# A change to a kernel

A Trainium2 kernel in raw Bass. Each change is traced through the code before it is run; then its result is given, and at the end why.

## The inputs

From the reference program:

~~~python
kernel_name = 'mk_macaron_d2_jaxref_r8_98ced8'
~~~

The reference program's inputs, by name, type and shape:

~~~text
L0_attn_x: float32 [2, 1024, 128]
L0_attn_W_attn: float32 [128, 384]
L0_attn_b_attn: float32 [384]
L0_attn_W_proj: float32 [128, 128]
L0_attn_b_proj: float32 [128]
L0_ffn_gate_w: float32 [8, 128]
L0_ffn_gate_bias: float32 [8]
L0_ffn_w1: float32 [8, 256, 128]
L0_ffn_w2: float32 [8, 128, 256]
L0_ffn_w3: float32 [8, 256, 128]
L0_ffn_sw1: float32 [256, 128]
L0_ffn_sw2: float32 [128, 256]
L0_ffn_sw3: float32 [256, 128]
L1_attn_Wq: float32 [128, 128]
L1_attn_bq: float32 [128]
L1_attn_Wk: float32 [128, 128]
L1_attn_bk: float32 [128]
L1_attn_Wv: float32 [128, 128]
L1_attn_bv: float32 [128]
L1_attn_Wo: float32 [128, 128]
L1_attn_bo: float32 [128]
L1_attn_rel_bias: float32 [32, 16]
L1_attn_W1: float32 [128, 128]
L1_attn_b1: float32 [128]
L1_attn_W2: float32 [128, 128]
L1_attn_b2: float32 [128]
L1_ffn_attn_norm_w: float32 [128]
L1_ffn_ffn_norm_w: float32 [128]
L1_ffn_qkv_w: float32 [128, 1536]
L1_ffn_qkv_b: float32 [1536]
L1_ffn_proj_w: float32 [1024, 128]
L1_ffn_proj_b: float32 [128]
L1_ffn_attn_sink: float32 [16]
L1_ffn_gate_w: float32 [128, 32]
L1_ffn_gate_b: float32 [32]
L1_ffn_W_up: float32 [32, 128, 256]
L1_ffn_W_down: float32 [32, 128, 128]
~~~

## The kernel

This version passes the check below. Parts that the changes do not touch are left out, as marked.

~~~python
import numpy as np
import concourse.bass as bass
from concourse import mybir
from contextlib import ExitStack
F32 = mybir.dt.float32
F32R = mybir.dt.float32r
BF16 = mybir.dt.bfloat16
U32 = mybir.dt.uint32
ACT = mybir.ActivationFunctionType
ALU = mybir.AluOpType
AX = mybir.AxisListType.X
D = 128
B, L = 2, 1024
T = B * L
NC = 512
NCH = T // NC
NT = T // 128
EPS = 1e-5
MASKED = -1e30
def chunk(n, width=NC):
    return slice(n * width, (n + 1) * width)
class Phase:
    cleared = []
    def __init__(self, nc, tag):
        self.nc, self.tag = nc, tag
    def __enter__(self):
        self.stack, self.semaphores = ExitStack(), []
        return self
    def __exit__(self, *what):
        self.stack.__exit__(*what)
        if self.semaphores and what[0] is None:
            for semaphore in Phase.cleared:
                self.nc.release_semaphore(semaphore)
            for semaphore in self.semaphores:
                self.nc.gpsimd.sem_clear(semaphore)
            Phase.cleared = self.semaphores
    def sb(self, name, shape, dt=F32):
        return self.stack.enter_context(self.nc.sbuf_tensor(f"{self.tag}_{name}", shape, dt))
    def ps(self, name, shape=(128, NC), dt=F32):
        return self.stack.enter_context(self.nc.psum_tensor(f"{self.tag}_{name}", list(shape), dt))
    def sem(self, name):
        self.semaphores.append(self.nc.alloc_semaphore(f"{self.tag}_{name}"))
        return self.semaphores[-1]
    def block(self):
        return self.stack.enter_context(self.nc.Block())
class Early:
    def __init__(self, phase, dram, *names):
        self.dram, self.names = dram, names
        self.loaded = phase.sem("early_loaded")
        self.sbuf = {name: phase.sb(name, list(dram[name].shape)) for name in names}
    def load(self, sp):
        for name in self.names:
            sp.dma_start(self.sbuf[name][:], self.dram[name]).then_inc(self.loaded, 16)
    def wait(self, engine):
        engine.wait_ge(self.loaded, 16 * len(self.names))
    def __getitem__(self, name):
        return self.sbuf[name]
def load_constants(nc, dram, sbuf):
    with Phase(nc, "load") as p:
        loaded = p.sem("loaded")
        zeroed = p.sem("zeroed")
        block = p.block()
        @block.sync
        def _(sp):
            for name in sbuf:
                if name in dram:
                    sp.dma_start(sbuf[name][:], dram[name]).then_inc(loaded, 16)
            sp.wait_ge(loaded, 16 * sum(name in dram for name in sbuf))
        @block.gpsimd
        def _(pool):
            pool.memset(sbuf["zero_bf"][:], 0.0).then_inc(zeroed, 1)
            pool.memset(sbuf["mean_w"][:], 1.0 / D).then_inc(zeroed, 1)
            pool.wait_ge(zeroed, 2)
# ... lines 74 to 93 stand in the diff
        spread2_done = p.sem("spread2_done")
        diagonals2 = [p.sem(f"diagonals2{s}") for s in range(2)]
        block = p.block()
        x = dst if center else src
        per_chunk = NC // 128
        @block.sync
# ... lines 100 to 107 stand in the diff
                columns[:, chunk(n, per_chunk)].unsqueeze(2).to_broadcast([128, per_chunk, 128]),
                ALU.mult).then_inc(done[n % 2], 1)
        @block.gpsimd
# ... lines 111 to 187 stand in the diff
                                             op1=ALU.mult).then_inc(scaled2, 1)
                    dve.wait_ge(scaled2, n + 1)
                dve.wait_ge(spread_done, n + 1)
                if weight is None:
                    dve.tensor_tensor(dst[:, chunk(n)], x[:, chunk(n)], spread[n][:],
                                      ALU.mult).then_inc(scaled, 1)
                else:
# ... lines 195 to 200 stand in the diff
        logits = p.ps("logits", [128, NT, E])
        turned = [p.ps(f"turned{n}") for n in range(NCH)]
        three = [128, NT, E]
        biased, scores, hit = p.sb("biased", three), p.sb("scores", three), p.sb("hit", three)
        combine = p.sb("combine", three)
        col, total = p.sb("col", [128, NT]), p.sb("total", [128, NT])
        top, place = p.sb("top", [128, NT, 8]), p.sb("place", [128, NT, 8], U32)
        placef, picked = p.sb("placef", [128, NT, 8]), p.sb("picked", [128, NT, 8])
        combine_T, ones = p.sb("combine_T", [E, T]), p.sb("ones", [1, T])
        logits_done, vec, exp_done = p.sem("logits_done"), p.sem("vec"), p.sem("exp_done")
        combine_done, turned_done = p.sem("combine_done"), p.sem("turned_done")
        copied, stored, shifted = p.sem("copied"), p.sem("stored"), p.sem("shifted")
        ones_set = p.sem("ones_set")
        high_done, low_done = p.sem("high_done"), p.sem("low_done")
        block = p.block()
        def over_experts(t):
            return t.unsqueeze(2).to_broadcast([128, NT, E])
        def over_tiles(t):
            return t.unsqueeze(1).to_broadcast([128, NT, E])
        @block.tensor
        def _(pe):
            for t in range(NT):
                mm = pe.matmul(logits[:, t, :], h[:, chunk(t, 128)], gate[:, 0:E], start=True, stop=True)
            mm.then_inc(logits_done, 1)
            pe.wait_ge(combine_done, 1)
            for t in range(NT):
                mm = pe.transpose(turned[t // 4][0:E, chunk(t % 4, 128)], combine[:, t, :],
                                  sbuf["ident"][:])
                if t % 4 == 3:
                    mm.then_inc(turned_done, 1)
        @block.scalar
        def _(act):
            for n in range(NCH):
                act.activation(cut_h[0][:, chunk(n)], h[:, chunk(n)], ACT.Copy).then_inc(high_done, 1)
            act.wait_ge(shifted, 1)
            if softmax_first:
                act.activation(scores[:], biased[:], ACT.Exp).then_inc(exp_done, 1)
            else:
                act.activation(picked[:, :, 0:K], top[:, :, 0:K], ACT.Exp).then_inc(exp_done, 1)
            for n in range(NCH):
                act.wait_ge(turned_done, n + 1)
                act.activation(combine_T[:, chunk(n)], turned[n][0:E, :], ACT.Copy).then_inc(copied, 1)
        @block.vector
        def _(dve):
            count = [0]
            def done(instruction):
                count[0] += 1
                instruction.then_inc(vec, 1)
                dve.wait_ge(vec, count[0])
            dve.wait_ge(logits_done, 1)
            if softmax_first:
                done(dve.tensor_reduce(col[:], logits[:], AX, ALU.max))
                dve.tensor_tensor(biased[:], logits[:], over_experts(col[:]),
                                  ALU.subtract).then_inc(shifted, 1)
                dve.wait_ge(exp_done, 1)
                done(dve.tensor_reduce(total[:], scores[:], AX, ALU.add))
                done(dve.reciprocal(total[:], total[:]))
                done(dve.tensor_tensor(scores[:], scores[:], over_experts(total[:]), ALU.mult))
                done(dve.tensor_tensor(biased[:], scores[:], over_tiles(bias), ALU.add))
            else:
                done(dve.tensor_tensor(biased[:], logits[:], over_tiles(bias), ALU.add))
            for t in range(NT):
                count[0] += 1
                dve.max(top[:, t, :], biased[:, t, :]).then_inc(vec, 1)
            for t in range(NT):
                dve.wait_ge(vec, count[0])
                dve.max_index(place[:, t, :], top[:, t, :], biased[:, t, :]).then_inc(vec, 1)
            count[0] += NT
            dve.wait_ge(vec, count[0])
            done(dve.tensor_copy(placef[:], place[:]))
            if not softmax_first:
                done(dve.tensor_copy(col[:], top[:, :, 0]))
                dve.tensor_tensor(top[:, :, 0:K], top[:, :, 0:K],
                                  col[:].unsqueeze(2).to_broadcast([128, NT, K]),
                                  ALU.subtract).then_inc(shifted, 1)
                dve.wait_ge(exp_done, 1)
                done(dve.tensor_reduce(total[:], picked[:, :, 0:K], AX, ALU.add))
                done(dve.reciprocal(total[:], total[:]))
                done(dve.tensor_tensor(picked[:, :, 0:K], picked[:, :, 0:K],
                                       total[:].unsqueeze(2).to_broadcast([128, NT, K]), ALU.mult))
            for k in range(K):
                into = combine if k == 0 else hit
                done(dve.tensor_tensor(into[:], over_tiles(sbuf["iota"][:, 0:E]),
                                       over_experts(placef[:, :, k]), ALU.is_equal))
                weight = scores[:] if softmax_first else over_experts(picked[:, :, k])
                done(dve.tensor_tensor(into[:], into[:], weight, ALU.mult))
                if 0 < k < K - 1:
                    done(dve.tensor_tensor(combine[:], combine[:], hit[:], ALU.add))
            dve.tensor_tensor(combine[:], combine[:], hit[:], ALU.add).then_inc(combine_done, 1)
        @block.gpsimd
        def _(pool):
            pool.memset(ones[:], 1.0).then_inc(ones_set, 1)
            pool.wait_ge(ones_set, 1)
            for n in range(NCH):
# ... lines 295 to 297 left out
            pool.wait_ge(low_done, NCH)
        @block.sync
        def _(sp):
# ... lines 301 to 303 left out
            sp.wait_ge(copied, NCH)
# ... lines 305 to 308 left out
def experts(nc, tag, sbuf, cut_h, x, weights, combine_dram, halves, routed, shared, inner=None):
    steps = NCH * halves
    width, down_width = halves * 256, halves * 128
    pairs = routed // 2
    LEAD, SLOTS = 3, 4
    BY_POOL = 4
    CUT_AT, CUT_DOWN_AT = 0, 2
    with Phase(nc, tag) as p:
        y = [p.ps(f"y{n}") for n in range(NCH)]
        gate_up = [p.ps(f"gate_up{s}", [128, 2, NC]) for s in range(2)]
# ... lines 319 to 345 left out
        def cut_hidden(engine, it, j):
            s = j % SLOTS
            engine.wait_ge(high_done, it * (2 * steps) + j + 1)
            engine.tensor_tensor(low[s][:], hidden[s][:], high[s][:], ALU.subtract
                                 ).then_inc(low_done[j % BY_POOL == BY_POOL - 1], 1)
        def pair_steps(engine, step):
            looped = pairs if shared else pairs - 1
            with engine.Fori(0, looped) as it:
# ... lines 354 to 382 left out
        def _(pool):
# ... lines 384 to 393 left out
            def step(it, j, following):
                slot = (j // steps + 1) % 2
                if following is not None and j % steps == CUT_AT:
                    cut_weights(following, slot)
                if following is not None and j % steps == CUT_DOWN_AT:
# ... lines 399 to 405 left out
        def _(pe):
            pe.sem_inc(down_done, EXPERT_CREDIT)
            for n in range(NCH):
                pe.matmul(y[n][:], sbuf["zero_bf"][:, 0:128], sbuf["zero_bf"][:, :], start=True,
                          stop=False, skip_group_check=True)
            def up(it, j):
# ... lines 412 to 415 left out
                for which in range(2):
                    at = slice(half * 256 + which * 128, half * 256 + which * 128 + 128)
                    for part, (a, b) in enumerate([(w_high, h_high), (w_high, h_low), (w_low, h_high)]):
                        mm = pe.matmul(gate_up[j % 2][:, which, :], a[slot][:, at], b[:, chunk(n)],
                                       start=(part == 0), stop=(part == 2))
                mm.then_inc(gate_up_done, 1)
            def down(it, j):
# ... lines 423 to 429 left out
                for a, b in [(down_high, high), (down_low, high), (down_high, low)]:
                    mm = pe.matmul(y[n][:], a[slot][:, chunk(half, 128)], b[j % SLOTS][:], start=False,
                                   stop=False, skip_group_check=True)
                mm.then_inc(down_done, 1)
# ... lines 434 to 442 left out
        def _(act):
# ... lines 444 to 454 left out
            def step(it, j, following):
# ... lines 456 to 460 left out
                if following is not None and j % steps == CUT_AT:
                    cut_weights(*at)
                if following is not None and j % steps == CUT_DOWN_AT:
# ... lines 464 to 470 left out
        def _(dve):
            dve.sem_inc(product_done, STEP_CREDIT)
            dve.sem_inc(hidden_done, EXPERT_CREDIT)
            if inner is not None:
                dve.scalar_tensor_tensor(out=x[:], in0=inner[:], scalar=0.5, in1=x[:], op0=ALU.mult,
                                         op1=ALU.add).then_inc(inner_added, 1)
            def step(it, j, following):
# ... lines 478 to 480 left out
                dve.tensor_tensor(hidden[s][:], gate_up[j % 2][:, 1, :], gated[s][:],
                                  ALU.mult).then_inc(product_done, 1)
# ... lines 483 to 487 left out
                dve.tensor_tensor(hidden[s][:], hidden[s][:], share[slot][:, chunk(n)],
                                  ALU.mult).then_inc(hidden_done, 1)
            pair_steps(dve, step)
            if inner is not None:
                dve.wait_ge(inner_added, 1)
            dve.wait_ge(down_done, total * steps + EXPERT_CREDIT)
            for n in range(NCH):
                dve.scalar_tensor_tensor(out=x[:, chunk(n)], in0=y[n][:], scalar=0.5,
                                         in1=x[:, chunk(n)], op0=ALU.mult,
                                         op1=ALU.add).then_inc(x_done, 1)
            dve.wait_ge(x_done, NCH)
HEADS, KV, DH = 16, 4, 64
REP = HEADS // KV
WINDOW = 128
def window_qkv(nc, tag, h, q, k, v, early):
    ROT, BLOCKS, W_SLOTS = 3, 10, 3
    V_AT = BLOCKS * 256
    with Phase(nc, tag) as p:
        acc = [p.ps(f"acc{s}", [128, 2, NC]) for s in range(ROT)]
        v_acc = [p.ps(f"v_acc{s}", [128, KV * DH]) for s in range(2)]
        w, cos, sin = early["win_qkv_w"], early["win_cos"], early["win_sin"]
        bias, v_bias = early["win_qk_b"], early["win_v_b"]
# ... lines 510 to 522 left out
        items = [(m, n) for m in range(BLOCKS) for n in range(NCH)]
# ... lines 524 to 527 left out
        def _(sp):
            for m in range(2):
                sp.wait_ge(rotated, NCH * (m + 1))
# ... lines 531 to 538 left out
        def _(pe):
            early.wait(pe)
            for t in range(NT):
# ... lines 542 to 545 left out
            pe.wait_ge(h_low_done, NCH)
            for i, (m, n) in enumerate(items):
# ... lines 548 to 551 left out
                for which in range(2):
                    for part, (a, b) in enumerate([(w_high, h_high), (w_high, h_low), (w_low, h_high)]):
                        mm = pe.matmul(acc[i % ROT][:, which, :], a[m % W_SLOTS][:, chunk(which, 128)],
                                       b[:, chunk(n)], start=(part == 0), stop=(part == 2))
                mm.then_inc(acc_done, 1)
        @block.scalar
        def _(act):
            for n in range(NCH):
                act.activation(h_high[:, chunk(n)], h[:, chunk(n)], ACT.Copy).then_inc(h_high_done, 1)
            early.wait(act)
            for m in range(BLOCKS):
                if m >= W_SLOTS:
                    act.wait_ge(acc_done, (m - W_SLOTS + 1) * NCH)
# ... lines 565 to 567 left out
        def _(dve):
# ... lines 569 to 572 left out
            for n in range(NCH):
# ... lines 574 to 577 left out
            for t in range(NT):
                dve.wait_ge(v_done, t + 1)
                dve.tensor_tensor(v[:, t + 1, :], v_acc[t % 2][:], v_bias[:], ALU.add).then_inc(v_copied, 1)
                if t >= NT - W_SLOTS:
                    cut(t - (NT - W_SLOTS))
            for i, (m, n) in enumerate(items):
# ... lines 584 to 587 left out
                for which, (into, factor, done) in enumerate(pairs):
                    dve.scalar_tensor_tensor(out=into[i % 4][:], in0=acc[i % ROT][:, which, :],
                                             scalar=bias[:, which, m:m + 1], in1=factor[:, chunk(n % 2)],
                                             op0=ALU.add, op1=ALU.mult).then_inc(done, 1)
                if n == 1 and W_SLOTS <= m + W_SLOTS - 1 < BLOCKS:
                    cut(m + W_SLOTS - 1)
            dve.wait_ge(v_copied, NT)
# ... lines 595 to 606 left out
def window_attention(nc, tag, sbuf, dram, q, k, v, spare):
    UNITS = NT * KV
    scale = DH ** -0.5
    with Phase(nc, tag) as p:
        scores = [p.ps(f"scores{s}", [128, REP, 256]) for s in range(2)]
        turned = p.ps("turned", [128, 2, REP * 128])
        outs = [p.ps(f"outs{s}") for s in range(2)]
# ... lines 614 to 624 left out
        inv = [p.sb(f"inv{s}", [128, REP]) for s in range(4)]
# ... lines 626 to 628 left out
        sum_ready, inv_ready, scaled = p.sem("sum_ready"), p.sem("inv_ready"), p.sem("scaled")
# ... lines 630 to 637 left out
        def _(pe):
            pe.wait_ge(masked, 2)
            def score(u):
                t, j = u // KV, u % KV
                bank = scores[u % 2]
                first = 1 if t % (NT // B) == 0 else 0
# ... lines 644 to 648 left out
                for m in range(2):
                    for e in range(2):
                        rows = slice(64 * e, 64 * e + 64)
                        mm = pe.matmul(bank[:, 2 * e + m, :], q[rows, 2 * j + m, chunk(t, 128)],
                                       k[rows, j, t * 128:t * 128 + 256], start=False, stop=(m == 1))
                mm.then_inc(scored, 1)
            def turn(u):
                pe.wait_ge(scaled, u + 1)
# ... lines 657 to 659 left out
                for kt in range(2):
                    for r in range(REP):
                        mm = pe.transpose(turned[:, kt, chunk(r, 128)],
                                          probs[u % 4][:, r, chunk(kt, 128)], sbuf["ident"][:])
                mm.then_inc(turned_done, 1)
            def out(pair, kt):
# ... lines 666 to 671 left out
                for e in range(2):
                    mm = pe.matmul(outs[pair % 2][64 * e:64 * e + 64, :],
# ... lines 674 to 676 left out
                if kt == 1:
                    mm.then_inc(out_done, 1)
# ... lines 679 to 688 left out
        def _(dve):
# ... lines 690 to 692 left out
            dve.tensor_scalar(sink[:, 1, :], sink[:, 0, :], -1.0, None, ALU.mult).then_inc(negated, 1)
# ... lines 694 to 698 left out
            def with_sink(u):
                j, s = u % KV, u % 4
                dve.wait_ge(raw_max, u + 1)
                dve.scalar_tensor_tensor(out=neg_max[s][:], in0=neg_max[s][:], scalar=scale,
                                         in1=sink[:, 1, REP * j:REP * j + REP], op0=ALU.mult,
# ... lines 704 to 713 left out
            def invert(u):
                s = u % 4
                dve.wait_ge(sum_ready, u + 1)
                dve.reciprocal(inv[s][:], sums[s][:]).then_inc(inv_ready, 1)
            def normalize(u):
                dve.wait_ge(inv_ready, u + 1)
                for r in range(REP):
                    done = dve.tensor_scalar(probs[u % 4][:, r, :], probs[u % 4][:, r, :],
                                             inv[u % 4][:, r:r + 1], None, ALU.mult)
                done.then_inc(scaled, 1)
# ... lines 724 to 744 left out
        def _(act):
            def exponentials(u):
                s = u % 4
                act.wait_ge(max_ready, u + 1)
                for r in range(REP):
                    act.activation(probs[s][:, r, :], scores[u % 2][:, r, :], ACT.Exp,
                                   bias=neg_max[s][:, r:r + 1], scale=scale,
# ... lines 752 to 775 left out
def project(nc, tag, pieces, early, name, resid, out, load=False):
    count = len(pieces)
    with Phase(nc, tag) as p:
        acc = [p.ps(f"acc{n}") for n in range(NCH)]
# ... lines 780 to 787 left out
        def _(pe):
            early.wait(pe)
            for n in range(NCH):
                for c in range(count):
                    mm = pe.matmul(acc[n][:], w[:, c, :], pieces[c][:, chunk(n)], start=(c == 0),
                                   stop=(c == count - 1))
                mm.then_inc(acc_done, 1)
        @block.vector
        def _(dve):
            early.wait(dve)
            for n in range(NCH):
# ... lines 799 to 802 left out
            dve.wait_ge(added, NCH)
def window_block(nc, tag, sbuf, dram, x, h):
    with Phase(nc, tag) as p:
        u = p.sb("u", [128, T])
        with Phase(nc, tag + "s") as inner:
            q = inner.sb("q", [128, 8, T])
            k = inner.sb("k", [128, KV, T + 128])
            v = inner.sb("v", [128, NT + 1, KV * DH])
            with Phase(nc, tag + "w") as weights:
                early = Early(weights, dram, "win_qkv_w", "win_qk_b", "win_v_b", "win_cos", "win_sin")
                feature_norm(nc, tag + "n", sbuf, x, u, EPS, second=(h, sbuf["win_norm"][:, 0:1]),
# ... lines 814 to 819 left out
        feature_norm(nc, tag + "o", sbuf, u, h, EPS, center=False, weight=sbuf["win_norm"][:, 1:2])
# ... lines 821 to 825 left out
NH, HD = 16, 8
PARTS = 3
GROUPS = B * NH // 4
MAX_ROW = 96
GRANULE_TILES = L // 128
def transform(nc, tag, h, early, name, out):
    with Phase(nc, tag) as p:
        acc = [p.ps(f"acc{s}") for s in range(4)]
# ... lines 834 to 837 left out
        def _(pe):
            early.wait(pe)
            for i in range(NCH):
                pe.matmul(acc[i][:], w[:, 0, :], h[:, chunk(i)], start=True, stop=True).then_inc(acc_done, 1)
        @block.scalar
        def _(act):
            early.wait(act)
            for i in range(NCH):
                act.wait_ge(acc_done, i + 1)
                act.activation(out[:, chunk(i)], acc[i][:], ACT.Identity, bias=b[:, 0:1]).then_inc(copied, 1)
class Narrow:
# ... lines 849 to 861 left out
    def store(self, sp, dst, src, sem):
        if self.positions_split:
            for d in range(HD):
                sp.dma_start(dst[:, d, :].rearrange("n (c t) -> c n t", t=64),
                             src[d::HD, :].rearrange("c (n t) -> c n t", t=64)).then_inc(sem, 16)
            return HD
        for b in range(B):
            sp.dma_start(dst[b * NH:(b + 1) * NH, :, :], src[:, chunk(b, L)]).then_inc(sem, 16)
        return B
    def store_part(self, sp):
# ... lines 872 to 875 left out
        for half in range(2):
            dst = self.dram["q_parts"][i, :, half, :, :].rearrange("d n q -> n d q")
            if self.positions_split:
                self.stores += self.store(sp, dst, self.q_parts[64 * half:64 * half + 64, i, :], self.stored)
                continue
            for b in range(B):
                sp.dma_start(dst[b * NH:(b + 1) * NH, :, :],
                             self.q_parts[:, i, chunk(2 * b + half)]).then_inc(self.stored, 16)
                self.stores += 1
    def memset(self, pool, into, value):
        if self.sets:
            pool.wait_ge(self.set, self.sets)
        pool.memset(into, value).then_inc(self.set, 1)
# ... lines 889 to 899 left out
def qkv_in_parts(nc, tag, dram, narrow, h, early, name, v):
    ROT = 6
    positions_split = narrow.positions_split
    order = ([2] if v is not None else []) + [0, 1]
    VALUES = NCH if v is not None else 0
    items = [(m, n) for m in order for n in range(NCH)]
    with Phase(nc, tag) as p:
        acc = [p.ps(f"acc{s}") for s in range(ROT)]
# ... lines 908 to 916 left out
        def _(sp):
            if v is not None:
                sp.wait_ge(v_done, VALUES)
                narrow.store(sp, dram["v_heads"][:, 0, :, :], v[:], narrow.v_stored)
            for m, i in narrow.unstored[:1 if positions_split else 2 * PARTS]:
                sp.wait_ge(cut[i], NCH * (m + 1))
# ... lines 923 to 942 left out
        def _(act):
            early.wait(act)
            for i in range(len(items) + 2):
                if i < VALUES:
                    m, n = items[i]
                    act.wait_ge(acc_done, i + 1)
                    act.activation(v[:, chunk(n)], acc[i % ROT][:], ACT.Identity, bias=b[:, m:m + 1]
# ... lines 950 to 973 left out
def narrow_attention(nc, tag, sbuf, dram, narrow, causal):
    scale = HD ** -0.5 if causal else 1.0
# ... lines 976 to 997 left out
    with Phase(nc, tag) as p:
        m_bank = [p.ps(f"m_bank{s}") for s in range(3)]
        e_bank = [p.ps(f"e_bank{s}", [128, 2, NC]) for s in range(2)]
        o_bank = p.ps("o_bank")
# ... lines 1002 to 1025 left out
        def over_groups(engine, step):
            with engine.Fori(0, 2) as it:
# ... lines 1028 to 1115 left out
        def _(pe):
            pe.sem_inc(pv_done, NG)
            pe.wait_ge(prepared, 2 if causal else 1)
            def m_item(group, s, m):
# ... lines 1120 to 1128 left out
                diagonal = causal and k0 + width == (qt + 1) * 128
                mm = pe.matmul(bank[:, 0:width], q_slot[s][0:MAX_ROW, qt // 4, hh, chunk(qt % 4, 128)],
                               k_slot[s][0:MAX_ROW, hh, k0:k0 + width], start=True, stop=not diagonal)
                if diagonal:
                    mm = pe.matmul(bank[:, width - 128:width], ident_bf[:], mask[:, 0, :],
                                   start=False, stop=True)
                mm.then_inc(m_done, 1)
            def scores(group, s, g, pair):
# ... lines 1137 to 1140 left out
                for a in range(2):
                    hh = 2 * pair + a
                    diagonal = causal and lo == kt * 128
                    mm = pe.matmul(e_bank[pair][:, a, 0:width], k_slot[s][:, hh, chunk(kt, 128)],
                                   q_slot[s][:, qh, hh, lo - qh * NC:], start=True, stop=not diagonal)
                    if diagonal:
                        mm = pe.matmul(e_bank[pair][:, a, 0:128], ident_bf[:], mask[:, 1, :],
                                       start=False, stop=True)
                mm.then_inc(e_done, 1)
            def values(group, s, g):
# ... lines 1151 to 1157 left out
                for hh in range(4):
                    mm = pe.matmul(o_bank[32 * hh:32 * hh + 32, at:at + width],
                                   v_slot[s][:, kt, chunk(hh, 32)], probs[g % 2][:, hh, 0:width],
                                   start=first, stop=last, skip_group_check=True)
                mm.then_inc(pv_done, 1)
# ... lines 1163 to 1185 left out
        def _(dve):
# ... lines 1187 to 1203 left out
            def negate(group, m, qh):
# ... lines 1205 to 1210 left out
                dve.tensor_scalar(neg_max[:, qh, :], maxima[:, 0, cols], -1.0, None,
                                  ALU.mult).then_inc(neg_done, 1)
# ... lines 1213 to 1221 left out
        def _(act):
            act.sem_inc(exp_done, 2)
            act.sem_inc(o_copied, 1)
            def exponentials(group, g):
                qh, kt, lo, width = granules[g]
                act.wait_ge(pv_done, count(group, NG, g - 1 + NG))
                for pair in range(2):
                    act.wait_ge(e_done, count(group, 2 * NG, 2 * g + pair + 1))
                    act.activation(probs[g % 2][:, 2 * pair:2 * pair + 2, 0:width],
                                   e_bank[pair][:, :, 0:width], ACT.Exp, scale=scale).then_inc(exp_done, 1)
# ... lines 1232 to 1246 left out
def narrow_values(nc, tag, h, narrow, early):
    with Phase(nc, tag) as p:
        acc = [p.ps(f"acc{s}", [128, 128]) for s in range(4)]
# ... lines 1250 to 1258 left out
        def _(pe):
            early.wait(pe)
            for t in range(NT):
# ... lines 1262 to 1266 left out
        def _(dve):
            early.wait(dve)
            for t in range(NT):
# ... lines 1270 to 1275 left out
def collect_heads(nc, tag, dram, att, positions_split, add=None):
    with Phase(nc, tag) as p:
        compact = p.sb("compact", [128, B * NH * L // 128])
        inverse = p.sb("inverse", [128, T])
        extra = p.sb("extra", [128, T]) if add is not None else None
        compact_loaded, inverted, stored = p.sem("compact_loaded"), p.sem("inverted"), p.sem("stored")
        loaded, scaled = p.sem("loaded"), p.sem("scaled")
        block = p.block()
        heads_out, inverse_totals = dram["heads_out"], dram["inverse_totals"]
        sources = [(att, heads_out), (inverse, None)] + ([(extra, add)] if add is not None else [])
        count = (HD if positions_split else B) * len(sources)
        @block.sync
        def _(sp):
            sp.dma_start(compact[:], heads_out[:, HD, :]).then_inc(compact_loaded, 16)
            for into, source in sources:
                if source is None:
# ... lines 1292 to 1294 left out
                if positions_split:
                    for d in range(HD):
                        rows = inverse_totals if source is None else source[:, d, :]
                        sp.dma_start(into[d:128:HD, :].rearrange("c (n t) -> c n t", t=64),
                                     rows.rearrange("n (c t) -> c n t", t=64)).then_inc(loaded, 16)
                    continue
                for b in range(B):
                    n = slice(b * NH, (b + 1) * NH)
                    rows = (inverse_totals[n, :].unsqueeze(1).to_broadcast([NH, HD, L])
                            if source is None else source[n, 0:HD, :])
                    sp.dma_start(into[:, chunk(b, L)], rows).then_inc(loaded, 16)
        @block.vector
        def _(dve):
            dve.wait_ge(compact_loaded, 16)
            dve.reciprocal(compact[:], compact[:]).then_inc(inverted, 1)
            dve.wait_ge(loaded, 16 * count)
            dve.tensor_tensor(att[:], att[:], inverse[:], ALU.mult).then_inc(scaled, 1)
            dve.wait_ge(scaled, 1)
            if add is not None:
                dve.tensor_tensor(att[:], att[:], extra[:], ALU.add).then_inc(scaled, 1)
                dve.wait_ge(scaled, 2)
# ... lines 1316 to 1329 left out
def turn_values(nc, tag, sbuf, dram, narrow, v_true):
    width = 2 * SPAN + 2
    with Phase(nc, tag) as p:
        acc = [p.ps(f"acc{s}", [128, 128]) for s in range(4)]
        v = p.sb("v", [128, B, L])
        ordered = p.sb("ordered", [128, B, L])
        loaded, done, copied = p.sem("loaded"), p.sem("done"), p.sem("copied")
        sorted_ = p.sem("sorted")
        table_acc = p.ps("table_acc", [NH, 2, NC])
# ... lines 1339 to 1361 left out
        def _(pe):
# ... lines 1363 to 1367 left out
            for t in range(2 * NT):
                if t == NT:
# ... lines 1370 to 1372 left out
                src = v if t < NT else ordered
                pe.transpose(acc[t % 4][:], src[:, (t % NT) // 8, chunk(t % 8, 128)],
                             sbuf["ident"][:]).then_inc(done, 1)
# ... lines 1376 to 1386 left out
        def _(dve):
            for t in range(2 * NT):
                b, kt = (t % NT) // 8, t % 8
                dve.wait_ge(done, t + 1)
                if t < NT:
# ... lines 1392 to 1396 left out
def relative_bias(nc, tag, sbuf, dram, narrow, v_true, out):
    with Phase(nc, tag) as p:
        acc = [p.ps(f"acc{s}", [128, 4, 128]) for s in range(2)]
        turned = [p.ps(f"turned{s}", [128, 128]) for s in range(2)]
        flip = p.sb("flip", [128, 128])
        window = [p.sb(f"window{s}", [128, 640]) for s in range(4)]
        after = p.sb("after", [128, B, 6, 128])
        before = p.sb("before", [128, B, 6, 128])
# ... lines 1405 to 1414 left out
        def _(sp):
            sp.dma_start(flip[:], dram["flip"]).then_inc(loaded, 16)
            base = dram["bias_table"]
            for h in range(NH):
                if h >= 4:
                    sp.wait_ge(head_done, h - 3)
                src = bass.AP(tensor=base.tensor, offset=base.offset + h * width,
                              ap=[[1, 128], [1, 640]])
                sp.dma_start(window[h % 4][:], src).then_inc(window_loaded[h % 4], 16)
            sp.wait_ge(out_copied, NT)
# ... lines 1425 to 1428 left out
        def _(pe):
# ... lines 1430 to 1432 left out
            for h in range(NH):
# ... lines 1434 to 1438 left out
                for delta in (0, 1, -1, 2, -2):
# ... lines 1440 to 1450 left out
                    mm = pe.matmul(to, lhs, rhs, start=(delta == 0), stop=(delta == -2),
                                   skip_group_check=True)
                mm.then_inc(head_done, 1)
            pe.wait_ge(group_copied, 4)
            for t in range(NT):
# ... lines 1456 to 1472 left out
        def _(act):
            while narrow.unstored:
                narrow.store_part(act)
            for t in range(NT):
# ... lines 1477 to 1527 left out
def build(nc, dram, out):
    Phase.cleared = []
    with ExitStack() as stack:
        sbuf = {}
        for name, shape, dt in [
            ("x", [128, T], F32), ("ident", [128, 128], F32), ("mean_w", [128, 128], F32),
# ... lines 1534 to 1554 left out
def host_arrays(i):
    a = {}
    f = lambda v: np.ascontiguousarray(v, dtype=np.float32)
    a["x"] = f(np.asarray(i["L0_attn_x"]).reshape(T, D).T)
# ... lines 1559 to 1572 left out
    a["attn_qk_w"] = f(w[:, :256].reshape(D, 2, D))
    a["attn_qk_b"] = f(b[:256].reshape(2, D).T)
# ... lines 1575 to 1596 left out
    columns = np.concatenate([np.arange(k_at, v_at), np.arange(k_at)])
    partners = columns.reshape(-1, 2)[:, ::-1].reshape(-1)
    both = np.stack([columns.reshape(10, 128), partners.reshape(10, 128)], 1)
# ... lines 1600 to 1609 left out
    before, own = np.where(ki >= qi, 0.0, MASKED), np.where(ki <= qi, 0.0, MASKED)
# ... lines 1611 to 1615 left out
    proj = g("proj_w").reshape(2, 2, REP, DH, D)[:, :, HEAD_ORDER]
    a["win_proj_w"] = f(proj.transpose(1, 3, 0, 2, 4).reshape(128, 8, D))
# ... lines 1618 to 1627 left out
def declare(nc, arrays):
# ... lines 1629 to 1632 left out
    out = nc.dram_tensor("out_0", [D, T], F32, kind="ExternalOutput").ap()
    return dram, out
def kernel(**inputs):
# ... lines 1636 to 1642 left out
    return np.ascontiguousarray(r.results[0]["out_0"].T).reshape(B, L, D)
~~~

## The check

Each version is built for the chip and then run in the instruction-level simulator with its race detector on. The run must end, and the outputs must be finite and agree with the reference within bounds. A version can fail by a data race, a semaphore race, a deadlock, NaN or inf, wrong values, a read of memory that it has not written, or a refusal by the build. The simulator fills memory that was never written with NaN and refuses most reads of bytes that still belong to an earlier tile.

## Change 1, to the kernel above

~~~diff
--- before.py
+++ after.py
@@ -74,20 +74,21 @@
 def feature_norm(nc, tag, sbuf, src, dst, eps, center=True, weight=None, second=None,
                  early=None):
     with Phase(nc, tag) as p:
-        mean = [p.ps(f"mean{n}") for n in range(3)] if center else None
-        power = p.ps("power", [128, NT])
+        mean = [p.ps(f"mean{s}") for s in range(2)] if center else None
+        power = [p.ps(f"power{s}", [128, NT // NCH]) for s in range(2)]
         spread = [p.ps(f"spread{n}") for n in range(NCH)]
         square = p.sb("square", [128, T])
         diagonal = p.sb("diagonal", [128, T])
         dev, inv = p.sb("dev", [128, NT]), p.sb("inv", [128, NT])
         if second is not None:
             diagonal2 = p.sb("diagonal2", [128, T])
-            inv2 = p.sb("inv2", [128, NT])
-            spread2 = mean + spread[0:1]
-        eps_col = p.sb("eps_col", [128, 1])
+            power_sb, inv2, dev2 = p.sb("power_sb", [128, NT]), p.sb("inv2", [128, NT]), p.sb("dev2", [128, NT])
+            spread2 = mean + spread[0:2]
+        eps_col = p.sb("eps_col", [128, 2])
         mean_done, centered, squared = p.sem("mean_done"), p.sem("centered"), p.sem("squared")
         power_done, dev_done, inv_done = p.sem("power_done"), p.sem("dev_done"), p.sem("inv_done")
         eps_set, scaled, spread_done = p.sem("eps_set"), p.sem("scaled"), p.sem("spread_done")
+        primed = p.sem("primed")
         diagonals = [p.sem(f"diagonals{s}") for s in range(2)]
         column, dev2_done, inv2_done, scaled2 = (p.sem("column"), p.sem("dev2_done"), p.sem("inv2_done"),
                                                  p.sem("scaled2"))
@@ -100,8 +101,7 @@
         def _(sp):
             if early is not None:
                 early.load(sp)
-        def lay(engine, n, columns, columns_done, into, done):
-            engine.wait_ge(columns_done, 1)
+        def lay(engine, n, columns, into, done):
             engine.tensor_tensor(
                 into[:, chunk(n)].rearrange("p (t c) -> p t c", c=128),
                 sbuf["ident"][:].unsqueeze(1).to_broadcast([128, per_chunk, 128]),
@@ -111,77 +111,97 @@
         def _(pool):
             pool.memset(eps_col[:], eps / D ** 2).then_inc(eps_set, 1)
             for n in range(1, NCH, 2):
-                lay(pool, n, inv, inv_done, diagonal, diagonals)
+                pool.wait_ge(inv_done, n + 1)
+                lay(pool, n, inv, diagonal, diagonals)
             for n in range(1, NCH if second is not None else 0, 2):
-                lay(pool, n, inv2, inv2_done, diagonal2, diagonals2)
+                pool.wait_ge(inv2_done, 1)
+                lay(pool, n, inv2, diagonal2, diagonals2)
         @block.tensor
         def _(pe):
-            if center:
-                for n in range(NCH):
-                    if n >= 3:
-                        pe.wait_ge(centered, n - 2)
-                    pe.matmul(mean[n % 3][:], sbuf["mean_w"][:], src[:, chunk(n)], start=True,
-                              stop=True).then_inc(mean_done, 1)
-            for t in range(NT):
-                if t % per_chunk == 0:
-                    pe.wait_ge(squared, t // per_chunk + 1)
-                mm = pe.matmul(power[:, t:t + 1], square[:, chunk(t, 128)], sbuf["mean_w"][:, 0:1],
-                               start=True, stop=True)
-            mm.then_inc(power_done, 1)
-            for n in range(NCH):
+            def average(n):
+                if n >= 2:
+                    pe.wait_ge(centered, n - 1)
+                pe.matmul(mean[n % 2][:], sbuf["mean_w"][:], src[:, chunk(n)], start=True,
+                          stop=True).then_inc(mean_done, 1)
+            def powers(n):
+                pe.wait_ge(squared, n + 1)
+                if n >= 2:
+                    pe.wait_ge(dev_done, n - 1)
+                    if second is not None:
+                        pe.wait_ge(column, n - 1)
+                for t in range(per_chunk):
+                    mm = pe.matmul(power[n % 2][:, t:t + 1], square[:, chunk(n * per_chunk + t, 128)],
+                                   sbuf["mean_w"][:, 0:1], start=True, stop=True)
+                mm.then_inc(power_done, 1)
+            def widen(n):
                 pe.wait_ge(diagonals[n % 2], n // 2 + 1)
                 pe.matmul(spread[n][:], sbuf["mean_w"][:], diagonal[:, chunk(n)], start=True,
                           stop=True).then_inc(spread_done, 1)
+            if center:
+                average(0)
+                average(1)
+            powers(0)
+            if center:
+                average(2)
+            powers(1)
+            if center:
+                average(3)
+            powers(2)
+            widen(0)
+            powers(3)
+            for n in range(1, NCH):
+                widen(n)
             for n in range(NCH if second is not None else 0):
                 pe.wait_ge(diagonals2[n % 2], n // 2 + 1)
-                if n == 3:
-                    pe.wait_ge(scaled, 1)
+                if n >= 2:
+                    pe.wait_ge(scaled, n - 1)
+                else:
+                    pe.wait_ge(centered, NCH)
                 pe.matmul(spread2[n][:], sbuf["mean_w"][:], diagonal2[:, chunk(n)], start=True,
                           stop=True).then_inc(spread2_done, 1)
         @block.scalar
         def _(act):
-            for n in range(NCH):
+            def squares(n):
                 if center:
                     act.wait_ge(centered, n + 1)
                 act.activation(square[:, chunk(n)], x[:, chunk(n)], ACT.Square).then_inc(squared, 1)
+            def deviations(n):
+                act.wait_ge(power_done, n + 1)
+                act.activation(dev[:, chunk(n, per_chunk)], power[n % 2][:], ACT.Sqrt,
+                               bias=eps_col[:, 0:1], scale=1.0 / D ** 2).then_inc(dev_done, 1)
             act.wait_ge(eps_set, 1)
-            act.wait_ge(power_done, 1)
-            act.activation(dev[:], power[:], ACT.Sqrt, bias=eps_col[:, 0:1],
-                           scale=1.0 / D ** 2).then_inc(dev_done, 1)
+            act.activation(dev[:, 0:1], sbuf["mean_w"][:, 0:1], ACT.Sqrt, bias=eps_col[:, 0:1]
+                           ).then_inc(primed, 1)
+            squares(0)
+            squares(1)
+            act.wait_ge(primed, 1)
+            deviations(0)
+            squares(2)
+            deviations(1)
+            squares(3)
+            deviations(2)
+            deviations(3)
             if second is not None:
-                act.wait_ge(column, 2)
-                act.activation(dev[:], inv2[:], ACT.Sqrt, bias=eps_col[:, 0:1],
+                act.wait_ge(column, NCH + 2)
+                act.activation(dev2[:], inv2[:], ACT.Sqrt, bias=eps_col[:, 0:1],
                                scale=1.0 / D ** 4).then_inc(dev2_done, 1)
         @block.vector
         def _(dve):
-            if center:
-                for n in range(NCH):
+            def centre(n):
+                if center:
                     dve.wait_ge(mean_done, n + 1)
-                    dve.tensor_tensor(dst[:, chunk(n)], src[:, chunk(n)], mean[n % 3][:],
+                    dve.tensor_tensor(dst[:, chunk(n)], src[:, chunk(n)], mean[n % 2][:],
                                       ALU.subtract).then_inc(centered, 1)
-            dve.wait_ge(dev_done, 1)
-            dve.reciprocal(inv[:], dev[:]).then_inc(inv_done, 1)
-            if second is not None:
-                dve.wait_ge(inv_done, 1)
-                dve.tensor_tensor(inv2[:], inv[:], inv[:], ALU.mult).then_inc(column, 1)
-                dve.wait_ge(column, 1)
-                dve.tensor_tensor(inv2[:], inv2[:], power[:], ALU.mult).then_inc(column, 1)
-            for n in range(0, NCH, 2):
-                lay(dve, n, inv, inv_done, diagonal, diagonals)
-            if second is not None:
-                dve.wait_ge(dev2_done, 1)
-                dve.reciprocal(inv2[:], dev[:]).then_inc(column, 1)
-                dve.wait_ge(column, 3)
-                dve.scalar_tensor_tensor(out=inv2[:], in0=inv2[:], scalar=1.0 / D, in1=inv[:],
-                                         op0=ALU.mult, op1=ALU.mult).then_inc(inv2_done, 1)
-                for n in range(0, NCH, 2):
-                    lay(dve, n, inv2, inv2_done, diagonal2, diagonals2)
-            if center:
-                dve.wait_ge(centered, NCH)
-            for n in range(NCH):
+            def inverse(n):
+                dve.wait_ge(dev_done, n + 1)
+                dve.reciprocal(inv[:, chunk(n, per_chunk)], dev[:, chunk(n, per_chunk)]).then_inc(inv_done, 1)
                 if second is not None:
-                    if n == 3:
-                        dve.wait_ge(scaled, 1)
+                    dve.tensor_copy(power_sb[:, chunk(n, per_chunk)], power[n % 2][:]).then_inc(column, 1)
+                if n % 2 == 0:
+                    dve.wait_ge(inv_done, n + 1)
+                    lay(dve, n, inv, diagonal, diagonals)
+            def scale(n):
+                if second is not None:
                     dve.wait_ge(spread2_done, n + 1)
                     dve.scalar_tensor_tensor(out=second[0][:, chunk(n)], in0=x[:, chunk(n)],
                                              scalar=second[1], in1=spread2[n][:], op0=ALU.mult,
@@ -195,6 +215,35 @@
                     dve.scalar_tensor_tensor(out=dst[:, chunk(n)], in0=x[:, chunk(n)],
                                              scalar=weight, in1=spread[n][:],
                                              op0=ALU.mult, op1=ALU.mult).then_inc(scaled, 1)
+            centre(0)
+            centre(1)
+            inverse(0)
+            centre(2)
+            inverse(1)
+            centre(3)
+            if center:
+                dve.wait_ge(centered, NCH)
+            inverse(2)
+            if second is None:
+                scale(0)
+            inverse(3)
+            if second is not None:
+                dve.wait_ge(inv_done, NCH)
+                dve.wait_ge(column, NCH)
+                dve.tensor_tensor(inv2[:], inv[:], inv[:], ALU.mult).then_inc(column, 1)
+                dve.wait_ge(column, NCH + 1)
+                dve.tensor_tensor(inv2[:], inv2[:], power_sb[:], ALU.mult).then_inc(column, 1)
+                dve.wait_ge(dev2_done, 1)
+                dve.reciprocal(inv2[:], dev2[:]).then_inc(column, 1)
+                dve.wait_ge(column, NCH + 3)
+                dve.scalar_tensor_tensor(out=inv2[:], in0=inv2[:], scalar=1.0 / D, in1=inv[:],
+                                         op0=ALU.mult, op1=ALU.mult).then_inc(inv2_done, 1)
+                dve.wait_ge(inv2_done, 1)
+                for n in range(0, NCH, 2):
+                    lay(dve, n, inv2, diagonal2, diagonals2)
+                scale(0)
+            for n in range(1, NCH):
+                scale(n)
             dve.wait_ge(scaled, NCH)
 def router(nc, tag, sbuf, h, cut_h, gate, bias, combine_dram, E, K, softmax_first):
     with Phase(nc, tag) as p:
~~~

### Trace

1. Hunks in order.
   - Allocations: `mean` goes from 3 to 2 tensors and `power` from one [128, 16] to two [128, 4]. `power_sb` and `dev2` are added, `spread2` becomes `mean + spread[0:2]`, `eps_col` becomes [128, 2], and semaphore `primed` is added.
   - `lay` loses its wait; Pool waits `inv_done` n+1 or `inv2_done` 1 itself.
   - PE work is split into `average`, `powers`, `widen` and interleaved.
   - ACT is split into `squares` and `deviations`, after a priming Sqrt into `dev[:, 0:1]`.
   - DVE is split into `centre`, `inverse`, `scale`; the order moves to the second hunk's tail.

2. Shapes. D=128, T=2048, NC=512, NCH=4, NT=16, `per_chunk`=4, so `NT // NCH` = 4. `powers(n)` writes columns 0..3 of `power[n % 2]` from `square` tiles 4n..4n+3; n=3 gives tiles 12..15. `deviations(n)` writes `dev[:, 4n:4n+4]` from the whole [128, 4]. Every column read has been written, and no index leaves its buffer.

3. PSUM space. Before: 3 + 1 + 4 = 8 banks. After: 2 + 2 + 4 = 8, if each tensor takes its own bank. Could the two 16-byte `power` tensors share a bank, so that PE writing `power[1]` meets ACT reading `power[0]`? The allocator is not printed. The old order placed full-bank `spread` tensors after a 64-byte `power`, and a matmul output may not cross a bank, so some bank alignment takes place. `window_qkv` declares three two-bank `acc` and two 1 KiB `v_acc`, used as alternating buffers between PE and DVE, which suits one bank each. No printed line shows packing, though separate banks are not proved outright; a small doubt remains.

4. `mean` reuse. `average(n)` for n >= 2 does `pe.wait_ge(centered, n - 1)`. n=2 rewrites `mean[0]` after centered 1 (`centre(0)` has read it); n=3 rewrites `mean[1]` after centered 2. `centre(n)` waits `mean_done` n+1. Closed by the `centered` wait.

5. `power` reuse. ACT reads `power[0]` in `deviations(0)` and DVE copies it in `inverse(0)`. `powers(2)` waits `dev_done` 1 and, with `second`, `column` 1; `powers(3)` waits 2 and 2. Could ACT and DVE read one bank together, a collision even for two reads according to the Trainium skill's PSUM page? `inverse(n)` begins with `dve.wait_ge(dev_done, n + 1)`, so the copy starts after ACT's read of that bank has completed. ACT may then be reading the other `power` tensor, which is where step 3's doubt sits. Without `second`, only ACT reads, and `dev_done` covers it.

6. Deadlock, with the queues walked together.
   - PE: averages 0 and 1 are free. `powers(0)` needs squared 1, which ACT gives after centered 1.
   - `average(2)` needs centered 1. `powers(1)` needs squared 2, which needs centered 2; DVE does `centre(0)` and `centre(1)` first.
   - DVE `inverse(0)` needs dev_done 1; ACT runs squares 0 and 1, then `deviations(0)` on power_done 1.
   - `centre(2)` needs mean_done 3, already issued. ACT `squares(2)` needs centered 3, which precedes `inverse(1)` on DVE. `deviations(1)` then feeds `inverse(1)`.
   - `centre(3)` needs mean_done 4: `average(3)` follows `powers(1)` and needs centered 2. `squares(3)` needs centered 4.
   - `powers(2)` needs squared 3, dev_done 1, column 1, all earlier. `deviations(2)` feeds `inverse(2)`.
   - `widen(0)` needs diagonals[0] 1 from `inverse(0)`. `powers(3)` needs squared 4, dev_done 2, column 2.
   - Without `second`, DVE stands in `scale(0)` before `inverse(3)`: it needs spread_done 1, and `widen(0)` precedes `powers(3)` on PE. No cycle.
   - `widen(1)`: Pool at inv_done 2. `widen(2)`: diagonals[0] 2 from `inverse(2)`. `widen(3)`: Pool at inv_done 4. All are reached.

7. The second spread. `spread2` = mean0, mean1, spread0, spread1. PE for n=0 and 1 waits `centered` NCH, so DVE is done with both mean banks. n=2 waits scaled 1, which `scale(0)` gives after reading `spread[0]`; n=3 waits scaled 2 for `spread[1]`. Could DVE wait on PE in a circle? `scale(0)` needs spread2_done 1 and spread_done 1, `scale(1)` needs 2, and neither needs n=2 or n=3. `scale(2)` needs spread2_done 3, which follows scaled 1. The removed DVE wait on `scaled` at n==3 loses no order, because spread2_done 4 already follows scaled 2. Closed.

8. `column` counts. Four copies give 4; `inv * inv` gives 5 and DVE waits NCH+1=5; the product gives 6 and ACT waits NCH+2=6; the reciprocal gives 7 and DVE waits NCH+3=7. All increments come from DVE, whose queue the Trainium skill calls strict FIFO, so PE's waits at 1 and 2 can only mean the first and second copies. Overwriting `inv2` after ACT's read is ordered by `dev2_done`. The first product is preceded by waits on `inv_done` 4 and `column` 4, so all of `inv` and `power_sb` has landed.

9. Same-engine hazards, since a DVE read after write needs a semaphore wait or an explicit drain. `lay(dve, n, inv, ...)` in `inverse` has `dve.wait_ge(inv_done, n + 1)` before it. `inv2` lays follow `inv2_done` 1. `scale` reads `dst` written by `centre`, after `dve.wait_ge(centered, NCH)`, which stands before the early `scale(0)`. Inside `scale`, the wait on `scaled2` remains. Could `scale(0)` overwrite `dst` chunk 0 while ACT still squares it? `squares(0)` → squared 1 → `powers(0)` → power_done 1 → dev_done 1 → DVE; ordered.

10. The priming activation. It reads `mean_w`, memset to 1/D in `load_constants`, and `eps_col` after `eps_set` 1; Sqrt of a positive value is finite. It writes `dev[:, 0:1]`, which `deviations(0)` rewrites after `act.wait_ge(primed, 1)`. DVE reads only after dev_done 1. Column 1 of the widened `eps_col` is written by the memset and never used.

11. Pool and DVE both write `diagonal`, in separate chunks (odd and even), on separate semaphores `diagonals[1]` and `diagonals[0]`, so each semaphore has one incrementing engine. `widen(2)` needs 2 on the first and `widen(3)` 2 on the second; each gets exactly two.

12. `center=False`: `mean` is None, every `average` call is guarded, `centre` does nothing, `squares` skips its wait, and the `centered` waits are guarded or lie under `second`. The printed call with `second` uses the default `center=True`; the use of `mean + ...` with None would have failed before as well.

13. Arithmetic. dev = sqrt(power/D² + eps/D²), as before. `inv2` takes `power_sb` in place of `power` with the same values, and the Sqrt goes to `dev2`, read by the reciprocal. Each quantity is unchanged, only cut by chunk.

14. Operand legality. `tensor_copy` PSUM to SBUF in fp32 is legal on VectorE. The product now has both inputs in SBUF, all 128 partitions starting at 0. Pool never touches PSUM. SBUF growth is two 64-byte rows plus a few bytes, too small to settle a sum.

15. Weighing. No ordering, count or value fault was found. The riskiest new access is PE rewriting `power[n % 2]` under ACT's and DVE's reads, closed by `pe.wait_ge(dev_done, n - 1)` with `pe.wait_ge(column, n - 1)`. What remains is the unseen PSUM placement of the two small tensors, where a shared bank would be a data race. The forecast is that the version passes.

Verdict before the run: it passes the check (chance of passing: 88 in 100).

### Result

The version passed the check. It also gave the right result on a Trainium2 chip.

## Why change 1 passed

A near version failed with a data race:

~~~text
PsumBankConflict: PSUM bank conflict (core 0): Activation READ(g1n_power0) and the earlier DVE READ(g1n_power0) both use PSUM bank 2, partitions 0-31, and nothing orders them: the earlier instruction is DVE instruction #1007 and engine Activation is only synchronized with DVE instructions through #1006.
Prior Instruction I-7376 : DVE TensorCopy wait:S[g1n_power_done]>=1 out=[dt.float32@g1n_power_sb_set:[[16, 128], [1, 4]]] in=[dt.float32@g1n_power0_set:[[4, 128], [1, 4]]]  update:S[g1n_column]++1
[cut]
~~~

From that version to this one:

~~~diff
--- before.py
+++ after.py
@@ -194,9 +194,8 @@
                                       ALU.subtract).then_inc(centered, 1)
             def inverse(n):
-                if second is not None:
-                    dve.wait_ge(power_done, n + 1)
-                    dve.tensor_copy(power_sb[:, chunk(n, per_chunk)], power[n % 2][:]).then_inc(column, 1)
                 dve.wait_ge(dev_done, n + 1)
                 dve.reciprocal(inv[:, chunk(n, per_chunk)], dev[:, chunk(n, per_chunk)]).then_inc(inv_done, 1)
+                if second is not None:
+                    dve.tensor_copy(power_sb[:, chunk(n, per_chunk)], power[n % 2][:]).then_inc(column, 1)
                 if n % 2 == 0:
                     dve.wait_ge(inv_done, n + 1)
@@ -231,4 +230,5 @@
             if second is not None:
                 dve.wait_ge(inv_done, NCH)
+                dve.wait_ge(column, NCH)
                 dve.tensor_tensor(inv2[:], inv[:], inv[:], ALU.mult).then_inc(column, 1)
                 dve.wait_ge(column, NCH + 1)
~~~

The easiest place to break was `power[n % 2]`, a PSUM tensor with two readers on different engines: ACT's Sqrt in `deviations(n)` and, with `second`, DVE's `tensor_copy` into `power_sb`. The Trainium skill's PSUM page says that two different engines on one bank and quadrant collide even when both only read. The line that keeps them apart is `dve.wait_ge(dev_done, n + 1)`, which stands before the copy in `inverse(n)`. `dev_done` is raised by the very activation that reads the bank, so the copy starts after that read completes.

In the near version the copy came first, behind `dve.wait_ge(power_done, n + 1)`. ACT waits on the same `power_done`, so both engines were released together. The message names that pair: Activation READ and DVE READ of `g1n_power0`, bank 2, the DVE one being the `TensorCopy` with `wait:S[g1n_power_done]>=1`.

PE's later rewrite in `powers(n)` is held by `pe.wait_ge(dev_done, n - 1)` and, with `second`, `pe.wait_ge(column, n - 1)`. The later `dve.wait_ge(column, NCH)` makes the four copies into `power_sb` complete before the product that raises `column` to `NCH + 1`; the message shows no fault there.

The trace in hindsight. The forecast was right. Step 5 decided it: it asked about two readers of one bank and closed the question with `dve.wait_ge(dev_done, n + 1)`, the line whose absence before the copy failed the near version. Step 3 rested on an unseen allocator. The passing run reports no conflict between `power[0]` and `power[1]`, although ACT's `deviations(3)` and DVE's copy of `power[0]` in `inverse(2)` have no wait between them, so that doubt is settled for the checker. The correct chip result agrees but proves no placement. Two details are wrong and change nothing: step 1 puts DVE's new order at the second hunk's tail, but it stands in the fourth and last hunk, and step 11 names `diagonals[1]` before `diagonals[0]` and then lets `widen(2)` wait on the first, while `widen(2)` waits on `diagonals[0]` and `widen(3)` on `diagonals[1]`.

To carry over. When a change gives a PSUM tensor a second reader on another engine in the same bank and quadrant, check that one reader is ordered after the other reader's completion, as by a wait on a semaphore which that completion raises; a shared wait on the producer does not order the two reads.
